# Rebalancing the last tiles' work: VectorE and ScalarE hand-offs, PE waits and the PSUM homes of the late logits

A Trainium2 kernel in raw Bass, reviewed for correctness before it was run.

## The reference

~~~python
import numpy as np
import jax
import jax.numpy as jnp
def _softmax(x, axis=-1):
    return jax.nn.softmax(x, axis=axis)
def _gelu(x):
    return jax.nn.gelu(x, approximate=True)
def _silu(x):
    return jax.nn.silu(x)
def _sigmoid(x):
    return jax.nn.sigmoid(x)
def _layernorm(x, axis=-1, eps=1e-05):
    m = jnp.mean(x, axis=axis, keepdims=True)
    v = jnp.var(x, axis=axis, keepdims=True)
    return (x - m) / jnp.sqrt(v + eps)
def _scatter_add(tgt, idx, src, axis=0):
    return tgt.at[idx].add(src)
def _segment_sum(src, seg, n):
    return jax.ops.segment_sum(src, seg, n)
kernel_name = 'mk_xattn_ffn_d1_seqx_r4_524858'
def setup_inputs(seed: int=0):
    np.random.seed(seed)
    _w = jnp.asarray
    def _rec_inputs():
        import jax
        import jax.numpy as jnp
        _rk = jax.random.key(seed)
        x = -0.000125 + 0.9999 * jax.random.normal(jax.random.fold_in(_rk, 1), (2, 1024, 256), jnp.float32)
        _lenS = 1024 - jax.random.randint(jax.random.fold_in(_rk, 7), (2,), 0, max(1, 1024 // 4) + 1, jnp.int32)
        _lenS2 = 77 - jax.random.randint(jax.random.fold_in(_rk, 8), (2,), 0, max(1, 77 // 4) + 1, jnp.int32)
        _ctx_768P = jax.random.normal(jax.random.fold_in(_rk, 11), (2, 16, 192), jnp.float32)
        _ctx_768c = jax.random.dirichlet(jax.random.fold_in(_rk, 511), 0.3 * jnp.ones((16,), jnp.float32), (2, 77))
        _ctx_768t = jnp.einsum('bsk,bkd->bsd', _ctx_768c, _ctx_768P)
        _ctx_768t = _ctx_768t * jax.lax.rsqrt(jnp.mean(jnp.square(_ctx_768t)) + 1e-12) * 0.953939
        ctx_768 = -0.000191848 + 0.999787 * (_ctx_768t + 0.3 * jax.random.normal(jax.random.fold_in(_rk, 611), (2, 77, 192), jnp.float32))
        return (x, ctx_768)
    x, ctx_768 = _rec_inputs()
    def _L0_xattn_setup():
        import jax, jax.numpy as jnp
        import numpy as np
        NUM_HEADS = 8
        DIM_HEAD = 128
        SCALE = DIM_HEAD ** (-0.25)
        key = jax.random.key(seed)
        ks = jax.random.split(key, 7)
        B, Tq, Dq = (8, 1024, 256)
        Tk, Dc = (256, 192)
        inner = NUM_HEADS * DIM_HEAD
        s = lambda d: 1.0 / np.sqrt(d)
        return {'x': jax.random.normal(ks[0], (B, Tq, Dq), jnp.float32), 'context': jax.random.normal(ks[1], (B, Tk, Dc), jnp.float32), 'Wq': jax.random.normal(ks[2], (Dq, inner), jnp.float32) * s(Dq), 'Wk': jax.random.normal(ks[3], (Dc, inner), jnp.float32) * s(Dc), 'Wv': jax.random.normal(ks[4], (Dc, inner), jnp.float32) * s(Dc), 'Wo': jax.random.normal(ks[5], (inner, Dq), jnp.float32) * s(inner), 'bo': jnp.zeros((Dq,), jnp.float32)}
    _L0_xattn_all = _L0_xattn_setup()
    _L0_xattn_in = {k: v for k, v in _L0_xattn_all.items() if k in ('Wq', 'Wk', 'Wv', 'Wo', 'bo')}
    del _L0_xattn_all
    def _L0_ffn_setup():
        import jax, jax.numpy as jnp
        import numpy as np
        D_MODEL = 256
        EXPERT_DIM = 128
        N_EXPERTS = 8
        TOP_K = 2
        def _sq_relu(h):
            return jnp.square(jax.nn.relu(h))
        key = jax.random.key(seed)
        ks = jax.random.split(key, 6)
        s = 0.02
        x = jax.random.normal(ks[0], (2, 512, D_MODEL), dtype=jnp.float32)
        Ws1 = jax.random.normal(ks[1], (D_MODEL, EXPERT_DIM), dtype=jnp.float32) * s
        Ws2 = jax.random.normal(ks[2], (EXPERT_DIM, D_MODEL), dtype=jnp.float32) * s
        W1 = jax.random.normal(ks[3], (N_EXPERTS, D_MODEL, EXPERT_DIM), dtype=jnp.float32) * s
        W2 = jax.random.normal(ks[4], (N_EXPERTS, EXPERT_DIM, D_MODEL), dtype=jnp.float32) * s
        Wr = jax.random.normal(ks[5], (D_MODEL, N_EXPERTS), dtype=jnp.float32) * s
        return {'x': x, 'Ws1': Ws1, 'Ws2': Ws2, 'W1': W1, 'W2': W2, 'Wr': Wr}
    _L0_ffn_all = _L0_ffn_setup()
    _L0_ffn_in = {k: v for k, v in _L0_ffn_all.items() if k in ('Ws1', 'Ws2', 'W1', 'W2', 'Wr')}
    del _L0_ffn_all
    return {'x': x, 'ctx_768': ctx_768, 'L0_xattn_Wq': _L0_xattn_in['Wq'], 'L0_xattn_Wk': _L0_xattn_in['Wk'], 'L0_xattn_Wv': _L0_xattn_in['Wv'], 'L0_xattn_Wo': _L0_xattn_in['Wo'], 'L0_xattn_bo': _L0_xattn_in['bo'], 'L0_ffn_Ws1': _L0_ffn_in['Ws1'], 'L0_ffn_Ws2': _L0_ffn_in['Ws2'], 'L0_ffn_W1': _L0_ffn_in['W1'], 'L0_ffn_W2': _L0_ffn_in['W2'], 'L0_ffn_Wr': _L0_ffn_in['Wr']}
def reference(x, ctx_768, L0_xattn_Wq, L0_xattn_Wk, L0_xattn_Wv, L0_xattn_Wo, L0_xattn_bo, L0_ffn_Ws1, L0_ffn_Ws2, L0_ffn_W1, L0_ffn_W2, L0_ffn_Wr):
    import jax
    import jax.numpy as jnp
    def _L0_xattn_ref(x, context, Wq, Wk, Wv, Wo, bo):
        import jax, jax.numpy as jnp
        import numpy as np
        NUM_HEADS = 8
        DIM_HEAD = 128
        SCALE = DIM_HEAD ** (-0.25)
        B, Tq, _ = x.shape
        Tk = context.shape[1]
        h, C = (NUM_HEADS, DIM_HEAD)
        q = (x @ Wq).reshape(B, Tq, h, C) * SCALE
        k = (context @ Wk).reshape(B, Tk, h, C) * SCALE
        v = (context @ Wv).reshape(B, Tk, h, C)
        attn = jax.nn.softmax(jnp.einsum('bqhc,bkhc->bhqk', q, k), axis=-1)
        out = jnp.einsum('bhqk,bkhc->bqhc', attn, v).reshape(B, Tq, h * C)
        return out @ Wo + bo
    def _L0_ffn_ref(x, Ws1, Ws2, W1, W2, Wr):
        import jax, jax.numpy as jnp
        import numpy as np
        D_MODEL = 256
        EXPERT_DIM = 128
        N_EXPERTS = 8
        TOP_K = 2
        def _sq_relu(h):
            return jnp.square(jax.nn.relu(h))
        shape = x.shape
        xf = x.reshape(-1, D_MODEL)
        out_shared = _sq_relu(xf @ Ws1) @ Ws2
        logits = xf @ Wr
        top_vals, top_idx = jax.lax.top_k(logits, TOP_K)
        rw = jax.nn.softmax(top_vals.astype(jnp.float32), axis=-1).astype(x.dtype)
        onehot = jax.nn.one_hot(top_idx, N_EXPERTS, dtype=x.dtype)
        prob = jnp.einsum('tk,tke->te', rw, onehot)
        prob = jnp.trunc(prob)
        h = _sq_relu(jnp.einsum('td,edf->tef', xf, W1))
        y = jnp.einsum('tef,efd->ted', h, W2)
        out_routed = jnp.einsum('ted,te->td', y, prob)
        return (out_shared + out_routed).reshape(shape)
    x = x + _L0_xattn_ref(_layernorm(x, axis=-1), ctx_768, L0_xattn_Wq, L0_xattn_Wk, L0_xattn_Wv, L0_xattn_Wo, L0_xattn_bo)
    x = x + _L0_ffn_ref(_layernorm(x, axis=-1), L0_ffn_Ws1, L0_ffn_Ws2, L0_ffn_W1, L0_ffn_W2, L0_ffn_Wr)
    return x
_drawn_inputs = setup_inputs
def setup_inputs(seed=0):
    import zlib
    import numpy as np
    out = dict(_drawn_inputs(seed))
    spreads = {'L0_xattn_bo': (0.0, 0.1)}
    factors = {}
    for name, (base, spread) in spreads.items():
        noise = np.random.default_rng([zlib.crc32(name.encode()), seed]).standard_normal(out[name].shape)
        drawn = base * np.exp(spread * noise) if base else spread * noise
        out[name] = jnp.asarray(drawn.astype(out[name].dtype))
    for name, factor in factors.items():
        out[name] = (out[name] * factor).astype(out[name].dtype)
    return out
~~~

## The kernel before

This version passed the check below.

Parts that the change does not touch are left out, as marked.

~~~python
from contextlib import ExitStack
import concourse.bass as bass
from concourse import mybir
from concourse.alu_op_type import AluOpType as ALU
F32 = mybir.dt.float32
F32R = mybir.dt.float32r
I32 = mybir.dt.int32
ACT = mybir.ActivationFunctionType
X = mybir.AxisListType.X
P = 128
EPS = 1e-5
def live(t, tiles):
    return not isinstance(t, int) or 0 <= t < tiles
def program(nc, x, x_t, ctx_p, wq_t, wk_p, wv_p, wo, bo, ws1, ws2, w1, w2, wr, out):
    B, TQ, D = x.shape
    TK = ctx_p.shape[2] // B
    H = wo.shape[0] // P
    HG = H // 2
    WB = wk_p.shape[2] // P
    E, _, FE = w1.shape
    DCH = D // P
    BK = B * TK
    HK = H * TK
    HALF = H // 2 * TK
    KC = -(-HK // P)
    KLAST = HK - (KC - 1) * P
    TILES = B * TQ // P
    TG = TILES // 4
    NL = FE + E
    SCALE2 = float(P) ** -0.5
    assert B == 2 and FE == P and TILES % 4 == 0 and HALF <= 512 and KC == 5 and DCH == 2
    GATE_STEPS = 5
    OPEN_FROM = 272.0
    WARM_UP = 9
    HALFP = P // 2
    assert WB == HG + 2 and HG == 4
    PB = (KC - 1) * P
    XO = PB
    LO = XO + D
    HO = LO + P
    assert PB == 512 and HO + P == 1024
    with ExitStack() as ctx:
        def sb(name, shape, dt=F32):
            return ctx.enter_context(nc.sbuf_tensor(name, shape, dt))
        def psum(name, shape):
            return ctx.enter_context(nc.psum_tensor(name, shape, F32))
        def sem(name):
            return ctx.enter_context(nc.semaphore(name))
# ... lines 49 to 186 left out
        last_ready = sem("last_ready")
        last_logits = sem("last_logits")
        relu_done, h2_ready = sem("relu_done"), sem("h2_ready")
        top_done, logits_done = sem("top_done"), sem("logits_done")
        gap_done = sem("gap_done")
        exp_part = sem("exp_part")
# ... lines 193 to 202 left out
        def last_columns(t):
            return P if isinstance(t, int) and (t < 2 or t == TILES - 1) else 2 * P
        LAST = TILES - 2
        def late(t):
            return isinstance(t, int) and t >= LAST
        def probs_of(t):
            return probs_first if isinstance(t, int) and t < 2 else probs
        def first_one(t):
            return isinstance(t, int) and t == 0
        def main_turned(t):
            return s_ps[:, 0, 0:PB] if first_one(t) else g_ps[:, 0:PB]
        def last_turned(t, n):
            return s_ps[:, 2, 0:n] if first_one(t) else g_ps[:, LO:LO + n]
        def pt_bank(t, par, c):
            if first_one(t):
                return s_ps[:, 0, c * P:(c + 1) * P]
            return s_ps[:, 2 * par, (c - 2) * P:(c - 1) * P] if late(t) and c >= 2 else g_ps[:, c * P:(c + 1) * P]
        def pt_count(t, pair):
            return LAST + 2 * (t - LAST) + pair + 1 if late(t) else t + 1
        def x1_of(t, par):
            return x1_end[:, par, :] if late(t) else x1_tr[:, par, :]
        late_hidden = {LAST - 1: f_ps[:, D:D + FE], LAST: o_ps[:, 0:FE], LAST + 1: g_ps[:, 0:FE]}
        late_row_banks = {LAST - 2: f_ps[:, 0:D], LAST - 1: s_ps[:, 0, 0:D], LAST: s_ps[:, 3, 0:D], LAST + 1: s_ps[:, 2, 0:D]}
        late_logit_bank = s_ps[:, 1, :]
        def hidden_units(t):
            return late_hidden[t] if isinstance(t, int) and t >= LAST - 1 else f_ps[:, D:D + FE]
        def h2_of(t, par):
            return h2_end[:, :] if isinstance(t, int) and t == TILES - 1 else h2[:, par, :]
        def late_logit_rows(t):
            return late_logit_bank[:, (t - LAST + 1) * E:(t - LAST + 2) * E]
        x_rows = x.rearrange("b (n p) d -> p n b d", p=P)
        out_rows = out.rearrange("b (n p) d -> p n b d", p=P)
        xt_rows = x_t.rearrange("(c p) (b n) -> p c b n", p=P, b=B)
        y_pairs = y_sb[:, :, :].rearrange("p (n b) d -> p n b d", b=B)
        x_pairs = x_sb[:, :, :].rearrange("p (n b) d -> p n b d", b=B)
        NB = TQ // P
        GB = NB // 4
        def pairs(eng, first, last, step):
            with eng.Fori(first // 2, last // 2) as j:
                for par in range(2):
                    step(2 * j + par, par)
        def wait_apart(eng, semaphore, count):
            eng.wait_ge(const_ready, 4)
            eng.wait_ge(semaphore, count)
        block = ctx.enter_context(nc.Block())
        @block.sync
        def _(sp):
# ... lines 250 to 269 left out
            load_x(0)
            sp.dma_start(wsr_sb[:, :, 0:FE], ws1.rearrange("(c p) f -> p c f", p=P)).then_inc(wsr_in, 16)
            sp.dma_start(wsr_sb[:, :, FE:NL], wr.rearrange("(c p) e -> p c e", p=P)).then_inc(wsr_in, 16)
            load_wv(0)
            load_wv(1)
# ... lines 275 to 308 left out
        def _(pe):
# ... lines 310 to 341 left out
            def make_ut():
                for h in range(H):
                    if h == 0:
                        pe.wait_ge(wo_in, 16)
                    if h < H // 2:
                        pe.wait_ge(vt_copied, h + 1)
                    else:
                        pe.wait_ge(ut_copied, h - H // 2 + 1)
                    for c in range(DCH):
# ... lines 351 to 353 left out
            def u_chunk(b, c, to):
                rows = P if c < KC - 1 else KLAST
                for d in range(DCH):
                    mm = pe.transpose(to[0:rows, d * P:(d + 1) * P], ut_sb[:, d, b, c * P:c * P + rows], ident[:, :])
                return mm
            def make_u(b, i):
                pe.wait_ge(ut_copied, {(0, 0): 5, (1, 0): 7, (0, 1): 7, (1, 1): 8}[b, i])
# ... lines 361 to 363 left out
            def scores(t, par, parts=((0, 0), (0, 1), (1, 0), (1, 1))):
                if parts[0] == (0, 0):
                    pe.wait_ge(xt_ready, t + 1)
                    if not isinstance(t, int) or t >= 2:
                        pe.wait_ge(exp_done, 2 * t - 2)
                for half, c in parts:
                    if isinstance(t, int) and t == 0 and c == 0:
                        pe.wait_ge(alo_ready, (H // 2, H)[half])
                    cols = slice(half * HALF, (half + 1) * HALF)
                    mm = three(s_ps[:, 2 * par + half, 0:HALF], xt_hi[:, par, c, :], xt_lo[:, par, c, :],
                               a_hi[:, c, par, cols], a_lo[:, c, par, cols], c == 0, c == DCH - 1)
                if parts[-1] == (1, 1):
                    mm.then_inc(s_ready, 1)
            def transposes(t, par):
                if live(t, TILES):
                    pe.wait_ge(probs_ready, 2 * t + 1)
                    for c in range(KC):
                        if (c + 1) * P > HALF and c * P <= HALF:
                            pe.wait_ge(probs_ready, 2 * t + 2)
                        if isinstance(t, int) and t == TILES - 1 and c == KC - 2:
                            pe.wait_ge(probs_last, 1)
                        to = pt_bank(t, par, c) if c < KC - 1 else last_turned(t, P)
                        mm = pe.transpose(to, probs_of(t)[:, par, c * P:(c + 1) * P], ident[:, :])
                        if c == KC - 2 or (late(t) and c == 1):
                            mm.then_inc(pt_done, 1)
                if live(t - 2, TILES) and not (isinstance(t, int) and t == TILES - 1):
                    pe.wait_ge(h2_ready, t - 1)
                    mm = pe.transpose(g_ps[:, HO:HO + P], h2[:, par, :], ident[:, :])
                return mm
            def transposes_x1(t, par, mm):
                if live(t - 1, TILES):
                    pe.wait_ge(x1_ready, t)
                    for c in range(DCH):
                        mm = pe.transpose(g_ps[:, XO + c * P:XO + (c + 1) * P],
                                          x1_of(t - 1, 1 - par)[:, c * P:(c + 1) * P], ident[:, :])
                mm.then_inc(g_done, 1)
            def ffn_rows(t):
                pe.wait_ge(ptlo_last, t + 1)
                return three(f_ps[:, 0:D], pt_hi[:, KC * P:], pt_lo[:, KC * P:], ws2_hi[:, :], ws2_lo[:, :], True, True)
            def ffn(t, par):
                pe.wait_ge(g_ready, t)
                if not isinstance(t, int) or t >= 2:
                    pe.wait_ge(logits_done, t - 1)
                if not isinstance(t, int) or t >= 3:
                    pe.wait_ge(y_ready, t - 2)
                for c in range(DCH):
                    mm = pe.matmul(f_ps[:, D:D + NL], g_sb[:, c * P:(c + 1) * P], wsr_c[:, c, :],
                                   start=c == 0, stop=c == DCH - 1)
                if live(t - 2, TILES):
                    mm = ffn_rows(t)
                mm.then_inc(f_ready, 1)
            def attention(t, par):
                pe.wait_ge(ptlo_ready, pt_count(t, 0))
                for c in range(KC):
                    if isinstance(t, int) and t < 2 and c % 2 == 0:
                        if c < KC - 1:
                            pe.wait_ge(ulo_ready[t], c // 2 + 1)
                        else:
                            pe.wait_ge(ulastlo_ready, 1)
                    if c == 2 and late(t):
                        pe.wait_ge(ptlo_ready, pt_count(t, 1))
                    if c == KC - 1:
                        pe.wait_ge(ptlo_last, t + 1)
                    k = slice(0, P if c < KC - 1 else KLAST)
                    mm = three(o_ps[:, 0:D], pt_hi[k, c * P:(c + 1) * P], pt_lo[k, c * P:(c + 1) * P],
                               u_hi[k, par, c, :], u_lo[k, par, c, :], c == 0, c == KC - 1)
# ... lines 430 to 460 left out
            for c in range(DCH):
                mm = pe.matmul(wmean_bank[:, 0:NL], mean_of[:, :], wsr_sb[:, c, :], start=c == 0, stop=c == DCH - 1)
            mm.then_inc(wmean_ready, 1)
            scores(0, 0, ((1, 0), (1, 1)))
# ... lines 465 to 476 left out
            for b in range(B):
                mm = u_chunk(b, KC - 1, last_bank[:, b * D:(b + 1) * D])
            mm.then_inc(ulast_ready, 1)
            pe.wait_ge(ptlo_last, 1)
            scores(3, 1, ((0, 0), (0, 1)))
            pe.wait_ge(ulo_ready[1], 1)
            attention(0, 0)
            pe.wait_ge(ulo_ready[1], 2)
            step(1, 1)
            pe.wait_ge(ws2lo_ready, 1)
            pairs(pe, 2, TILES - 2, step)
            def turned_hidden(t, x1_t):
                pe.wait_ge(g_ready, t + 1)
                for c in range(DCH):
                    mm = pe.matmul(late_hidden[t], wsr_c[:, c, 0:FE], x1_t[:, c * P:(c + 1) * P], start=c == 0, stop=c == DCH - 1)
                mm.then_inc(f_ready, 1)
            def late_logits(t, x1_t):
                for c in range(DCH):
                    mm = pe.matmul(late_logit_rows(t), x1_t[:, c * P:(c + 1) * P], wsr_c[:, c, FE:NL],
                                   start=c == 0, stop=c == DCH - 1)
                mm.then_inc(last_logits, 1)
            def late_rows(t):
                pe.wait_ge(h2_ready, t + 1)
                pe.matmul(late_row_banks[t], h2_of(t, t % 2), ws2_sb[:, :], start=True, stop=True).then_inc(last_ready, 1)
            transposes_x1(LAST, 0, transposes(LAST, 0))
            attention(LAST, 0)
            pe.wait_ge(g_ready, LAST)
            mm = transposes(LAST + 1, 1)
            pe.wait_ge(logits_done, LAST - 1)
            pe.wait_ge(y_ready, LAST - 2)
            turned_hidden(LAST - 1, g_sb)
            transposes_x1(LAST + 1, 1, mm)
            attention(LAST + 1, 1)
            pe.wait_ge(h2_ready, LAST)
            pe.matmul(f_ps[:, 0:D], pt_hi[:, KC * P:], ws2_hi[:, :], start=True, stop=False)
            pe.matmul(f_ps[:, 0:D], pt_lo[:, KC * P:], ws2_hi[:, :], start=False, stop=False)
            pe.matmul(f_ps[:, 0:D], pt_hi[:, KC * P:], ws2_lo[:, :], start=False, stop=True).then_inc(last_ready, 1)
            late_logits(LAST - 1, g_sb)
            transposes_x1(TILES, 0, None)
            turned_hidden(LAST, g_last)
            turned_hidden(LAST + 1, g_sb)
            late_rows(LAST - 1)
            late_rows(LAST)
            late_rows(LAST + 1)
            pe.wait_ge(logits_done, LAST)
            late_logits(LAST, g_last)
            late_logits(LAST + 1, g_sb)
            pe.wait_ge(gs, 1)
            pe.matmul(o_ps[0:1, 0:1], gap_sum[:, :], ones[:, :], start=True, stop=False)
# ... lines 526 to 531 left out
            with pe.If(any_open > 0):
                pe.wait_ge(w12_in, 32)
                with pe.Fori(0, TILES) as t:
                    pe.wait_ge(r_x, t + 1)
                    for c in range(DCH):
                        mm = pe.transpose(g_ps[:, c * P:(c + 1) * P], xn[:, c * P:(c + 1) * P], ident[:, :])
                    mm.then_inc(r_xt, 1)
                    pe.wait_ge(r_xtc, t + 1)
                    for e in range(E):
                        for c in range(DCH):
                            mm = pe.matmul(s_ps[:, e // 4, (e % 4) * P:(e % 4 + 1) * P], w1_sb[:, e, c, :], xnt[:, c, :],
                                           start=c == 0, stop=c == DCH - 1)
                    mm.then_inc(r_h, 1)
# ... lines 545 to 550 left out
        def _(act):
            def copy_pairs(t, par):
                for pair in range(2):
                    act.wait_ge(pt_done, pt_count(t, pair))
                    act.activation(pt_hi[:, 2 * pair * P:2 * (pair + 1) * P], (g_ps[:, 0:2 * P], s_ps[:, 2 * par, 0:2 * P])[pair],
                                   ACT.Copy).then_inc(pthi_ready, 1)
            def copy_x1(t, to):
                act.wait_ge(g_done, t + 1)
                act.activation(to[:, :], g_ps[:, XO:XO + D], ACT.Copy).then_inc(g_ready, 1)
            def copy_last(t):
                n = last_columns(t)
                act.activation(pt_hi[:, PB:PB + n], last_turned(t, n), ACT.Copy).then_inc(pthi_last, 1)
            def copy_transposes(t, par):
                act.wait_ge(pt_done, t + 1)
                act.activation(pt_hi[:, 0:PB], main_turned(t), ACT.Copy).then_inc(pthi_ready, 1)
                if live(t - 1, TILES):
                    copy_x1(t, g_sb)
# ... lines 568 to 598 left out
            for g in range(H // 2):
                act.wait_ge(kt_ready, g + 1)
                act.activation(kt_sb[:, 2 * g:2 * g + 2, :].rearrange("p h n -> p (h n)"), s_ps[:, g, 0:2 * BK],
                               ACT.Copy, scale=SCALE2).then_inc(kt_copied, 1)
                if g == 0:
# ... lines 604 to 622 left out
                hi_of_u(b, i)
            act.wait_ge(ulast_ready, 1)
            act.activation(u_hi[0:KLAST, :, KC - 1, :], last_bank[0:KLAST, :].rearrange("p (b d) -> p b d", b=B),
                           ACT.Copy).then_inc(ulasthi_ready, 1)
            hi_of_u(1, 1)
            act.wait_ge(ws2_in, 16)
            act.activation(ws2_hi[:, :], ws2_sb[:, :], ACT.Copy).then_inc(ws2hi_ready, 1)
            step(1, 1)
            pairs(act, 2, TILES - 2, step)
            def scaled_rows(t):
                act.wait_ge(last_ready, t - LAST + 3)
                act.wait_ge(rvar2_done, t + 1)
                act.activation(y_part[:, t % 2, :], late_row_banks[t], ACT.Identity, scale=rvar2[:, t:t + 1]).then_inc(part_ready, 1)
            copy_pairs(LAST, 0)
            exps(LAST + 1, 1, 1)
            copy_pairs(LAST + 1, 1)
            relu(LAST - 1, 1)
            copy_x1(LAST + 1, g_last)
            copy_last(LAST + 1)
            scaled_rows(LAST - 2)
            copy_x1(TILES, g_sb)
            relu(LAST, 0)
            relu(LAST + 1, 1)
            scaled_rows(LAST - 1)
            act.wait_ge(y_late, 1)
            act.dma_start(out_rows[:, NB - 1, 0, :], y_sb[:, LAST, :]).then_inc(y_out, 16)
            act.wait_ge(y_pool, 2)
            act.dma_start(out_rows[:, NB - 2, 1, :], y_sb[:, LAST - 1, :]).then_inc(y_out, 16)
            act.wait_ge(gs, GATE_STEPS)
            any_open = act.value_load(flag[0:1, 0:1], min_val=0, max_val=1)
            with act.If(any_open > 0):
                act.wait_ge(gate_ready, 3)
                act.activation(gap_e[:, :], gap_s[:, :], ACT.Exp).then_inc(gate_ready, 1)
                with act.Fori(0, TILES) as t:
                    act.wait_ge(r_xt, t + 1)
                    act.activation(xnt, g_ps[:, 0:D].rearrange("p (c n) -> p c n", c=DCH), ACT.Copy).then_inc(r_xtc, 1)
                    act.wait_ge(r_h, t + 1)
                    for i in range(2):
                        a = act.activation(hr[:, 4 * i:4 * i + 4, :].rearrange("p e n -> p (e n)"), s_ps[:, i, :], ACT.Relu)
                    a.then_inc(r_relu, 1)
        @block.gpsimd
        def _(pool):
            def turned_x(t, par):
                if isinstance(t, int) and t % (2 * GB) == 0:
                    pool.wait_ge(xt_in[t // (2 * GB)], 32)
                if not isinstance(t, int) or t >= 2:
                    pool.wait_ge(s_ready, t - 1)
                src = xt_sb[:, :, par, bass.ds((t // 2) * P if isinstance(t, int) else block_col(t, par), P)]
                if isinstance(t, int) and t < 2:
                    pool.tensor_copy(xt_hi[:, par, :, :], src).then_inc(xthi_first, 1)
                    pool.wait_ge(xthi_first, t + 1)
                else:
                    pool.tensor_copy(xt_hi[:, par, :, :], src).then_inc(xthi_done, 1)
                    wait_apart(pool, xthi_done, t - 1)
                pool.tensor_tensor(xt_lo[:, par, :, :], src, xt_hi[:, par, :, :].bitcast(F32), ALU.subtract).then_inc(xt_ready, 1)
            def block_col(t, par):
                return (t - par) * (P // 2)
            def rstd_first(t):
                pool.wait_ge(var1_done, t + 1)
                pool.tensor_tensor(rstd1[:, t:t + 1], var1[:, t:t + 1], pow_neg[:, 0:1], ALU.pow).then_inc(rstd1_done, 1)
            def rstd_x(i):
                pool.wait_ge(var1_done, 2 * i + 2)
                at = bass.ds(2 * i, 2)
                pool.tensor_tensor(rstd1[:, at], var1[:, at], pow_neg[:, :], ALU.pow).then_inc(rstd1_done, 1)
            def normalise(t, par, half):
                pool.wait_ge(recip_ready, 2 * t + half + 1)
# ... lines 689 to 727 left out
            pool.wait_ge(ws2hi_ready, 1)
            pool.tensor_tensor(ws2_lo[:, :], ws2_sb[:, :], ws2_hi[:, :].bitcast(F32), ALU.subtract).then_inc(ws2lo_ready, 1)
            for i in range(1, 4):
                pool.wait_ge(xt_in[i], 32)
# ... lines 732 to 755 left out
        def _(dve):
# ... lines 757 to 775 left out
            def maxima(t, par):
                dve.wait_ge(s_ready, t + 1)
                dve.tensor_reduce(row_max[:, par, :].rearrange("p (i h) -> p i h", i=2),
                                  s_ps[:, 2 * par:2 * par + 2, 0:HALF].rearrange("p i (h k) -> p i h k", k=TK),
                                  X, ALU.max).then_inc(max_done, 1)
            def neg_maxima(t, par):
                if isinstance(t, int) and t < TG:
                    dve.wait_ge(rstd1_done, t + 1)
                dve.wait_ge(max_done, t + 1)
                dve.tensor_scalar(neg_max[:, par, :], row_max[:, par, :], rstd1[:, bass.ds(t, 1)], -1.0,
                                  ALU.mult, ALU.mult).then_inc(negmax_ready, 1)
            def reciprocals(t, par, half):
                dve.wait_ge(exp_done, 2 * t + half + 1)
                hs = slice(half * H // 2, (half + 1) * H // 2)
                dve.reciprocal(recip[:, par, hs], sums[:, par, hs]).then_inc(recip_ready, 1)
            def lo_of_transposes(t, par):
                if late(t):
                    for pair in range(2):
                        at = slice(2 * pair * P, 2 * (pair + 1) * P)
                        dve.wait_ge(pthi_ready, pt_count(t, pair))
                        dve.tensor_tensor(pt_lo[:, at], (g_ps[:, 0:2 * P], s_ps[:, 2 * par, 0:2 * P])[pair], pt_hi[:, at].bitcast(F32),
                                          ALU.subtract).then_inc(ptlo_ready, 1)
                    return
                dve.wait_ge(pthi_ready, t + 1)
                dve.tensor_tensor(pt_lo[:, 0:PB], main_turned(t), pt_hi[:, 0:PB].bitcast(F32),
                                  ALU.subtract).then_inc(ptlo_ready, 1)
            def lo_of_last(t, par):
                dve.wait_ge(pthi_last, t + 1)
                n = last_columns(t)
                dve.tensor_tensor(pt_lo[:, PB:PB + n], last_turned(t, n), pt_hi[:, PB:PB + n].bitcast(F32),
                                  ALU.subtract).then_inc(ptlo_last, 1)
            def attended(t, par):
                dve.wait_ge(o_ready, t + 1)
                dve.wait_ge(xb_ready, t + 1)
                if not isinstance(t, int) or 2 <= t < LAST:
                    dve.wait_ge(x1_kept, 8 * (t - par))
                dve.tensor_tensor(x1_of(t, par), o_ps[:, 0:D], xb_sb[:, par, :], ALU.add).then_inc(x1_ready, 1)
            def squares(t, par):
                dve.wait_ge(relu_done, t + 1)
                dve.tensor_tensor(h2_of(t, par), hidden_units(t), h_relu[:, par, :], ALU.mult).then_inc(h2_ready, 1)
            def top_logits(t, par):
                if isinstance(t, int) and t >= LAST - 1:
                    dve.wait_ge(last_logits, 1 if t < LAST else 3)
                    rows = late_logit_rows(t)
                else:
                    wait_apart(dve, f_ready, t + 1)
                    rows = f_ps[:, D + FE:D + NL]
                dve.max(top8[:, par, :], rows).then_inc(top_done, 1)
                if not late(t):
                    dve.tensor_copy(logits[:, t, :], rows).then_inc(logits_done, 1)
            def logit_gap(t, par):
                dve.wait_ge(top_done, t + 1)
                dve.tensor_scalar(gap[:, bass.ds(t, 1)], top8[:, par, 1:2], top8[:, par, 0:1], None, ALU.subtract).then_inc(gap_done, 1)
            def result(t, par):
                if late(t):
                    dve.wait_ge(last_ready, t - LAST + 3)
                    rows = late_row_banks[t]
                    x1_rows = x1_of(t, par)
                else:
                    dve.wait_ge(f_ready, t + 2)
                    rows = f_ps[:, 0:D]
                    dve.wait_ge(x1_kept, 8 * (t - par) + 16)
                    x1_rows = x1_sb[:, t, :]
                dve.wait_ge(rvar2_done, t + 1)
                dve.scalar_tensor_tensor(out=y_sb[:, t, :], in0=rows, scalar=rvar2[:, bass.ds(t, 1)],
                                         in1=x1_rows, op0=ALU.mult, op1=ALU.add).then_inc(y_late if late(t) else y_ready, 1)
            def step(t, par, ahead=None):
                lo_of_transposes(t, par)
                if live(t - 1, TILES):
                    stats_x1(t - 1, 1 - par)
# ... lines 846 to 853 left out
                if ahead:
                    aggregate_x(t + ahead, par)
                last_one = isinstance(t, int) and t == LAST - 1
                if not last_one:
                    reciprocals(t + 1, 1 - par, 1)
                if live(t - 1, TILES):
                    variance_x1(t - 1, 1 - par)
                neg_maxima(t + 2, par)
                if last_one:
                    reciprocals(t + 1, 1 - par, 1)
                if ahead:
                    variance_x(t + ahead, par)
                if live(t - 1, TILES):
                    rvar_x1(t - 1, 1 - par)
                    squares(t - 1, 1 - par)
                    top_logits(t - 1, 1 - par)
                attended(t, par)
                if live(t - 1, TILES):
                    logit_gap(t - 1, 1 - par)
                if live(t - 2, TILES):
                    result(t - 2, par)
                reciprocals(t + 2, par, 0)
            def all_stats_x(t, par):
                stats_x(t, par)
                dve.wait_ge(bn1_done, t + 1)
                aggregate_x(t, par)
                variance_x(t, par)
            def lo_of_u(b, i):
                dve.wait_ge(uhi_ready[b], i + 1)
                at = (slice(None), b, slice(2 * i, 2 * i + 2), slice(None))
                dve.tensor_tensor(u_lo[at], u_bank[b, i][:, :].rearrange("p (c d) -> p c d", c=2), u_hi[at].bitcast(F32),
                                  ALU.subtract).then_inc(ulo_ready[b], 1)
            dve.memset(mean_of[:, :], 1.0 / D).then_inc(fill_ready, 1)
            dve.memset(ones[:, :], 1.0).then_inc(fill_ready, 1)
            dve.memset(probs[:, :, HK:KC * P], 0.0).then_inc(fill_ready, 1)
            dve.memset(probs_first[:, :, HK:KC * P], 0.0).then_inc(fill_ready, 1)
            def mean_of_wq(i, first, heads, count):
                hs = slice(first, first + heads)
                dve.wait_ge(wq_in[i], 16)
                dve.tensor_reduce(wq_mean[:, 0, hs], wqt_sb[:, hs, :], X, ALU.add).then_inc(wqs, 1)
                dve.wait_ge(wqs, count)
                dve.tensor_scalar(wq_mean[:, 1, hs], wq_mean[:, 0, hs], -1.0 / D, None, ALU.mult).then_inc(wqs, 1)
            def lo_of_a(h):
                dve.wait_ge(ahi_ready, h + 1)
                at = (slice(None), slice(None), slice(None), slice(h * TK, (h + 1) * TK))
                dve.tensor_tensor(a_lo[at], a_banks[h][:, 0:DCH * BK].rearrange("p (c b k) -> p c b k", c=DCH, b=B),
                                  a_hi[at].bitcast(F32), ALU.subtract).then_inc(alo_ready, 1)
            mean_of_wq(0, 0, 1, 1)
            mean_of_wq(0, 1, 1, 3)
# ... lines 903 to 906 left out
            dve.wait_ge(wmean_ready, 1)
            dve.tensor_tensor(wsr_c[:, :, :], wsr_sb[:, :, :],
                              wmean_bank[:, 0:NL].unsqueeze(1).broadcast_to([P, DCH, NL]), ALU.subtract).then_inc(wsr_ready, 1)
            dve.wait_ge(x_in[0], 32)
            all_stats_x(0, 0)
# ... lines 912 to 917 left out
            all_stats_x(3, 1)
            reciprocals(0, 0, 0)
            reciprocals(0, 0, 1)
            maxima(2, 0)
            neg_maxima(2, 0)
            for h in range(H):
# ... lines 924 to 926 left out
                if h == 2:
                    reciprocals(1, 1, 0)
                if h == 5:
                    reciprocals(1, 1, 1)
            lo_of_transposes(0, 0)
            lo_of_last(0, 0)
            reciprocals(2, 0, 0)
            for b, i in ((0, 0), (1, 0), (0, 1)):
                lo_of_u(b, i)
            dve.wait_ge(ulasthi_ready, 1)
            dve.tensor_tensor(u_lo[0:KLAST, :, KC - 1, :], last_bank[0:KLAST, :].rearrange("p (b d) -> p b d", b=B),
                              u_hi[0:KLAST, :, KC - 1, :].bitcast(F32), ALU.subtract).then_inc(ulastlo_ready, 1)
            dve.wait_ge(x_in[1], 32)
            lo_of_u(1, 1)
            all_stats_x(4, 0)
            attended(0, 0)
            step(1, 1, TG)
            dve.wait_ge(x_in[2], 32)
            dve.wait_ge(x_in[3], 32)
            with dve.Fori(1, (TILES - TG) // 2) as j:
                dve.wait_ge(rstd1_done, j + TG)
                for par in range(2):
                    step(2 * j + par, par, TG)
            dve.wait_ge(rstd1_done, TILES // 2 + 2)
            for t in range(TILES - 4, LAST):
                step(t, t % 2)
            def part_reciprocals(first, semaphore, count):
                dve.wait_ge(semaphore, count)
                hs = slice(first, first + 2)
                dve.reciprocal(recip[:, 1, hs], sums[:, 1, hs]).then_inc(recip_ready, 1)
            lo_of_transposes(LAST, 0)
            dve.wait_ge(g_done, LAST + 1)
            dve.tensor_copy(pt_hi[:, PB:PB + 2 * P], g_ps[:, LO:LO + 2 * P]).then_inc(pthi_last, 1)
            lo_of_last(LAST, 0)
            part_reciprocals(H // 2, exp_part, 1)
            dve.tensor_copy(g_sb[:, :], g_ps[:, XO:XO + D]).then_inc(g_ready, 1)
            part_reciprocals(H - 2, exp_done, 2 * TILES)
            dve.wait_ge(recip_ready, 2 * TILES + 1)
            rows = probs[:, 1, HALF + 2 * TK:HK].rearrange("p (h k) -> p h k", k=TK)
            dve.tensor_tensor(rows, rows, recip[:, 1, H - 2:H].unsqueeze(2).broadcast_to([P, 2, TK]),
                              ALU.mult).then_inc(probs_last, 1)
            attended(LAST, 0)
            lo_of_transposes(LAST + 1, 1)
            stats_x1(LAST - 1, 1)
            squares(LAST - 1, 1)
            aggregate_x1(LAST - 1, 1)
            lo_of_last(LAST + 1, 1)
            stats_x1(LAST, 0)
            variance_x1(LAST - 1, 1)
            aggregate_x1(LAST, 0)
            rvar_x1(LAST - 1, 1)
# ... lines 978 to 988 left out
            dve.wait_ge(gap_early, 1)
            dve.tensor_tensor(gap_var[:, 0:LAST], gap_sq[:, 0:LAST], rvar2[:, 0:LAST], ALU.mult).then_inc(gap_early, 1)
            squares(LAST, 0)
            dve.wait_ge(gap_early, 2)
            dve.tensor_reduce(gap_sum[:, :], gap_var[:, 0:LAST], X, ALU.add).then_inc(gs, 1)
            squares(LAST + 1, 1)
            result(LAST, 0)
            result(LAST + 1, 1)
            for t in (LAST, LAST + 1):
                top_logits(t, t % 2)
                logit_gap(t, t % 2)
                dve.wait_ge(gap_done, t + 1)
                dve.scalar_tensor_tensor(out=gap_var[:, t:t + 1], in0=gap[:, t:t + 1], scalar=rvar2[:, t:t + 1],
                                         in1=gap[:, t:t + 1], op0=ALU.mult, op1=ALU.mult).then_inc(gs, 1)
            for t in (LAST, LAST + 1):
                dve.tensor_copy(logits[:, t, :], late_logit_rows(t)).then_inc(logits_done, 1)
            dve.wait_ge(gs, GATE_STEPS - 1)
            dve.tensor_scalar(flag[:, :], o_ps[0:1, 0:1], OPEN_FROM, None, ALU.is_ge).then_inc(gs, 1)
            dve.wait_ge(gs, GATE_STEPS)
            any_open = dve.value_load(flag[0:1, 0:1], min_val=0, max_val=1)
            with dve.If(any_open > 0):
                dve.wait_ge(x1_kept, 16 * (NB - 1))
                dve.wait_ge(x1_end_kept, 16)
                dve.wait_ge(y_pool, 2)
                dve.wait_ge(gate_ready, 2)
                dve.tensor_tensor(gap_s[:, :], gap[:, :], rstd2[:, :], ALU.mult).then_inc(gate_ready, 1)
                dve.wait_ge(gate_ready, 4)
                dve.tensor_scalar(gate[:, :], gap_e[:, :], 1.0, 1.0, ALU.add, ALU.is_le).then_inc(gate_ready, 1)
                dve.wait_ge(gate_ready, 5)
                with dve.Fori(0, TILES) as t:
                    dve.bn_stats(r_bn[:, :], x1_sb[:, t, :]).then_inc(r_dve, 1)
                    dve.tensor_reduce(gate_max[:, :], logits[:, t, :], X, ALU.max).then_inc(r_dve, 1)
                    dve.wait_ge(r_dve, 11 * t + 2)
                    dve.tensor_scalar(gate_e[:, :], logits[:, t, :], gate_max[:, 0:1], gate[:, bass.ds(t, 1)],
                                      ALU.is_equal, ALU.mult).then_inc(r_dve, 1)
                    dve.bn_aggr(r_mv[:, :], r_bn[:, :]).then_inc(r_dve, 1)
                    dve.wait_ge(r_dve, 11 * t + 4)
                    dve.tensor_scalar(xn, x1_sb[:, t, :], r_mv[:, 0:1], rstd2[:, bass.ds(t, 1)],
                                      ALU.subtract, ALU.mult).then_inc(r_x, 1)
                    dve.wait_ge(r_relu, t + 1)
                    dve.tensor_tensor(hr[:, :, :], hr[:, :, :], hr[:, :, :], ALU.mult).then_inc(r_hc, 1)
# ... lines 1030 to 1037 left out
                    acc.then_inc(r_acc, 1)
    return nc
def kernel(x, ctx_768, L0_xattn_Wq, L0_xattn_Wk, L0_xattn_Wv, L0_xattn_Wo, L0_xattn_bo,
           L0_ffn_Ws1, L0_ffn_Ws2, L0_ffn_W1, L0_ffn_W2, L0_ffn_Wr):
# ... lines 1042 to 1062 left out
    ins = [nc.dram_tensor(name, a.shape, mybir.dt.from_np(a.dtype), kind="ExternalInput").ap() for name, a in arrays.items()]
    out = nc.dram_tensor("out", x.shape, mybir.dt.from_np(x.dtype), kind="ExternalOutput").ap()
# ... lines 1065 to 1068 left out
~~~

## The change

The change shortens the tail of the kernel, where the last two tiles leave the software pipeline. ScalarE takes over the copy of the turned x1 of tile `LAST - 1`, `copy_x1(LAST, g_sb)`. VectorE moves one `result` and one `reciprocals` into gaps where it would otherwise wait. PE's wait for that x1 copy moves down to the single transpose that shares its bank. The last tile's logits get another PSUM bank, so the maximum of tile `LAST` can start before the final logits matmul has finished.

~~~diff
--- before.py
+++ after.py
@@ -222,15 +222,13 @@
         def x1_of(t, par):
             return x1_end[:, par, :] if late(t) else x1_tr[:, par, :]
         late_hidden = {LAST - 1: f_ps[:, D:D + FE], LAST: o_ps[:, 0:FE], LAST + 1: g_ps[:, 0:FE]}
         late_row_banks = {LAST - 2: f_ps[:, 0:D], LAST - 1: s_ps[:, 0, 0:D], LAST: s_ps[:, 3, 0:D], LAST + 1: s_ps[:, 2, 0:D]}
-        late_logit_bank = s_ps[:, 1, :]
+        late_logits_of = {LAST - 1: s_ps[:, 1, 0:E], LAST: s_ps[:, 1, E:2 * E], LAST + 1: f_ps[:, 0:E]}
         def hidden_units(t):
             return late_hidden[t] if isinstance(t, int) and t >= LAST - 1 else f_ps[:, D:D + FE]
         def h2_of(t, par):
             return h2_end[:, :] if isinstance(t, int) and t == TILES - 1 else h2[:, par, :]
-        def late_logit_rows(t):
-            return late_logit_bank[:, (t - LAST + 1) * E:(t - LAST + 2) * E]
         x_rows = x.rearrange("b (n p) d -> p n b d", p=P)
         out_rows = out.rearrange("b (n p) d -> p n b d", p=P)
         xt_rows = x_t.rearrange("(c p) (b n) -> p c b n", p=P, b=B)
         y_pairs = y_sb[:, :, :].rearrange("p (n b) d -> p n b d", b=B)
@@ -381,8 +379,10 @@
                         if (c + 1) * P > HALF and c * P <= HALF:
                             pe.wait_ge(probs_ready, 2 * t + 2)
                         if isinstance(t, int) and t == TILES - 1 and c == KC - 2:
                             pe.wait_ge(probs_last, 1)
+                        if isinstance(t, int) and t == TILES - 1 and c == KC - 1:
+                            pe.wait_ge(g_ready, LAST)
                         to = pt_bank(t, par, c) if c < KC - 1 else last_turned(t, P)
                         mm = pe.transpose(to, probs_of(t)[:, par, c * P:(c + 1) * P], ident[:, :])
                         if c == KC - 2 or (late(t) and c == 1):
                             mm.then_inc(pt_done, 1)
@@ -491,17 +491,16 @@
                     mm = pe.matmul(late_hidden[t], wsr_c[:, c, 0:FE], x1_t[:, c * P:(c + 1) * P], start=c == 0, stop=c == DCH - 1)
                 mm.then_inc(f_ready, 1)
             def late_logits(t, x1_t):
                 for c in range(DCH):
-                    mm = pe.matmul(late_logit_rows(t), x1_t[:, c * P:(c + 1) * P], wsr_c[:, c, FE:NL],
+                    mm = pe.matmul(late_logits_of[t], x1_t[:, c * P:(c + 1) * P], wsr_c[:, c, FE:NL],
                                    start=c == 0, stop=c == DCH - 1)
                 mm.then_inc(last_logits, 1)
             def late_rows(t):
                 pe.wait_ge(h2_ready, t + 1)
                 pe.matmul(late_row_banks[t], h2_of(t, t % 2), ws2_sb[:, :], start=True, stop=True).then_inc(last_ready, 1)
             transposes_x1(LAST, 0, transposes(LAST, 0))
             attention(LAST, 0)
-            pe.wait_ge(g_ready, LAST)
             mm = transposes(LAST + 1, 1)
             pe.wait_ge(logits_done, LAST - 1)
             pe.wait_ge(y_ready, LAST - 2)
             turned_hidden(LAST - 1, g_sb)
@@ -634,8 +633,9 @@
                 act.wait_ge(rvar2_done, t + 1)
                 act.activation(y_part[:, t % 2, :], late_row_banks[t], ACT.Identity, scale=rvar2[:, t:t + 1]).then_inc(part_ready, 1)
             copy_pairs(LAST, 0)
             exps(LAST + 1, 1, 1)
+            copy_x1(LAST, g_sb)
             copy_pairs(LAST + 1, 1)
             relu(LAST - 1, 1)
             copy_x1(LAST + 1, g_last)
             copy_last(LAST + 1)
@@ -787,15 +787,17 @@
             def reciprocals(t, par, half):
                 dve.wait_ge(exp_done, 2 * t + half + 1)
                 hs = slice(half * H // 2, (half + 1) * H // 2)
                 dve.reciprocal(recip[:, par, hs], sums[:, par, hs]).then_inc(recip_ready, 1)
+            def lo_of_pair(t, par, pair):
+                at = slice(2 * pair * P, 2 * (pair + 1) * P)
+                dve.wait_ge(pthi_ready, pt_count(t, pair))
+                dve.tensor_tensor(pt_lo[:, at], (g_ps[:, 0:2 * P], s_ps[:, 2 * par, 0:2 * P])[pair], pt_hi[:, at].bitcast(F32),
+                                  ALU.subtract).then_inc(ptlo_ready, 1)
             def lo_of_transposes(t, par):
                 if late(t):
-                    for pair in range(2):
-                        at = slice(2 * pair * P, 2 * (pair + 1) * P)
-                        dve.wait_ge(pthi_ready, pt_count(t, pair))
-                        dve.tensor_tensor(pt_lo[:, at], (g_ps[:, 0:2 * P], s_ps[:, 2 * par, 0:2 * P])[pair], pt_hi[:, at].bitcast(F32),
-                                          ALU.subtract).then_inc(ptlo_ready, 1)
+                    lo_of_pair(t, par, 0)
+                    lo_of_pair(t, par, 1)
                     return
                 dve.wait_ge(pthi_ready, t + 1)
                 dve.tensor_tensor(pt_lo[:, 0:PB], main_turned(t), pt_hi[:, 0:PB].bitcast(F32),
                                   ALU.subtract).then_inc(ptlo_ready, 1)
@@ -814,10 +816,10 @@
                 dve.wait_ge(relu_done, t + 1)
                 dve.tensor_tensor(h2_of(t, par), hidden_units(t), h_relu[:, par, :], ALU.mult).then_inc(h2_ready, 1)
             def top_logits(t, par):
                 if isinstance(t, int) and t >= LAST - 1:
-                    dve.wait_ge(last_logits, 1 if t < LAST else 3)
-                    rows = late_logit_rows(t)
+                    dve.wait_ge(last_logits, t - LAST + 2)
+                    rows = late_logits_of[t]
                 else:
                     wait_apart(dve, f_ready, t + 1)
                     rows = f_ps[:, D + FE:D + NL]
                 dve.max(top8[:, par, :], rows).then_inc(top_done, 1)
@@ -869,8 +871,10 @@
                     top_logits(t - 1, 1 - par)
                 attended(t, par)
                 if live(t - 1, TILES):
                     logit_gap(t - 1, 1 - par)
+                if last_one:
+                    return
                 if live(t - 2, TILES):
                     result(t - 2, par)
                 reciprocals(t + 2, par, 0)
             def all_stats_x(t, par):
@@ -953,14 +957,16 @@
             def part_reciprocals(first, semaphore, count):
                 dve.wait_ge(semaphore, count)
                 hs = slice(first, first + 2)
                 dve.reciprocal(recip[:, 1, hs], sums[:, 1, hs]).then_inc(recip_ready, 1)
-            lo_of_transposes(LAST, 0)
+            lo_of_pair(LAST, 0, 0)
+            reciprocals(LAST + 1, 1, 0)
+            lo_of_pair(LAST, 0, 1)
             dve.wait_ge(g_done, LAST + 1)
             dve.tensor_copy(pt_hi[:, PB:PB + 2 * P], g_ps[:, LO:LO + 2 * P]).then_inc(pthi_last, 1)
             lo_of_last(LAST, 0)
             part_reciprocals(H // 2, exp_part, 1)
-            dve.tensor_copy(g_sb[:, :], g_ps[:, XO:XO + D]).then_inc(g_ready, 1)
+            result(LAST - 3, 1)
             part_reciprocals(H - 2, exp_done, 2 * TILES)
             dve.wait_ge(recip_ready, 2 * TILES + 1)
             rows = probs[:, 1, HALF + 2 * TK:HK].rearrange("p (h k) -> p h k", k=TK)
             dve.tensor_tensor(rows, rows, recip[:, 1, H - 2:H].unsqueeze(2).broadcast_to([P, 2, TK]),
@@ -1000,9 +1006,9 @@
                 dve.wait_ge(gap_done, t + 1)
                 dve.scalar_tensor_tensor(out=gap_var[:, t:t + 1], in0=gap[:, t:t + 1], scalar=rvar2[:, t:t + 1],
                                          in1=gap[:, t:t + 1], op0=ALU.mult, op1=ALU.mult).then_inc(gs, 1)
             for t in (LAST, LAST + 1):
-                dve.tensor_copy(logits[:, t, :], late_logit_rows(t)).then_inc(logits_done, 1)
+                dve.tensor_copy(logits[:, t, :], late_logits_of[t]).then_inc(logits_done, 1)
             dve.wait_ge(gs, GATE_STEPS - 1)
             dve.tensor_scalar(flag[:, :], o_ps[0:1, 0:1], OPEN_FROM, None, ALU.is_ge).then_inc(gs, 1)
             dve.wait_ge(gs, GATE_STEPS)
             any_open = dve.value_load(flag[0:1, 0:1], min_val=0, max_val=1)
~~~

## The check

The check is the build for the chip, then a run in the instruction-level simulator with its race detector on. The run must end, and the outputs must be finite and agree with the reference within bounds. The ways it can end:

A. it passes
B. a data race: two accesses to the same memory (SBUF, PSUM or DRAM) that nothing orders, a PSUM bank conflict among them
C. a semaphore race: a wait that different increments can meet, or an increment or clear that is not ordered with a wait and can change what the wait sees
D. deadlock or hang: instructions wait on each other for ever, whether the build finds the cycle, the simulator stops, or the run times out
E. NaN or inf turns up in an output or on the way
F. wrong values: finite, but they differ from the reference by more than the check allows
G. a read of memory that was never written or still holds another tile's data, or an access out of bounds
H. the build refuses the kernel: no space, an operand or instruction that the hardware rules do not allow, or a check of the builder such as low-precision accumulation
I. the chip stops the program with an error

## The review, before the run

Sizes: TILES=16, LAST=14, KC=5, HALF=308. `g_ps` covers two banks: columns 0:512 (g0) and 512:1024 (g1, holding XO, LO and HO).

**Bank g1 at tile 14 (least trusted).** `copy_x1(LAST, g_sb)` makes ScalarE read XO after `g_done` 15. VectorE waits for the same `g_done` 15 and reads LO and HO in `dve.tensor_copy(pt_hi[:, PB:PB + 2 * P], ...)`, then LO and HO again in `lo_of_last(LAST, 0)`. No semaphore orders the two engines. Before the change VectorE did all three reads.
- Both sides only read, and the columns are disjoint (512:768 against 768:1024), so no bytes race.
- The Trainium skill's PSUM page says ScalarE and VectorE reads of one bank and quadrant also collide on silicon.
- ScalarE arrives after four exps and VectorE after about three 256-column operations, so overlap is possible. A detector that counts read against read would report it.

**PE against bank g1.** In `transposes(15)`, chunks 0 and 1 go to g0, and chunks 2 and 3 to `s_ps[:, 2]`. Only chunk 4 writes g1, behind the new `pe.wait_ge(g_ready, LAST)`. VectorE's g1 reads are closed by `ptlo_last` 15 in `attention(LAST, 0)`. Safe.

**g_ready and g_sb.** ScalarE's steps leave `g_ready` at 13. The three late copies make it 14, 15 and 16, now all from one engine. `turned_hidden(13)` waits for 14. The old reader of `g_sb`, `ffn(13)`, precedes the transposes that raise `g_done` to 15. Safe.

**Moved result(11).** It waits for `f_ready` 13, which `ffn(13)` gives. PE touches `f_ps` again only after `pe.wait_ge(y_ready, LAST - 2)`, which is 12, the count this result gives. ScalarE's next read of that bank, `relu(13)`, needs the matmul after that wait. The `x1_kept` wait is 8*10+16=96, which `attended(13)` had already required, so a pair-6 DMA in flight adds no new ambiguity.

**Moved reciprocals(15, half 0).** `recip_ready` still runs 30, 31, 32, 33 on VectorE. From the visible pipeline, `exp_done` 31 should come from ScalarE's step 13, before `copy_pairs(LAST, 0)`. The preceding `lo_of_pair` needs only the first half of tile 14's probabilities, hence only `recip_ready` 29. No cycle.

**Deadlock.** PE's `transposes(15)` needs `probs_ready` 31 and 32, `probs_last` and `g_ready` 14. `probs_last` follows `result(11)` on VectorE, which needs nothing from `transposes(15)`. ScalarE performs `copy_x1(LAST)` before it waits for `pt_done` 17. The early return in `step(13)` comes after `attended` and `logit_gap`, so `x1_ready` 14 still arrives.

**Late logits in f_ps[:, 0:8].** The old reader is `scaled_rows(LAST - 2)`. On ScalarE it precedes `relu(15)`, which gives `relu_done` 16. `squares(15)` then gives `h2_ready` 16, and `late_rows(15)` waits for that before the new write. This relies on in-order completion within an engine, as the existing groups that increment only on their last instruction do. `squares(13)` was closed earlier by `h2_ready` 14. No other accumulation group is open in the bank.

**last_logits.** The waits are 1, 2 and 3 for tiles 13, 14 and 15, and PE increments in that order. While VectorE reads tile 14 in `s_ps[:, 1]`, PE writes bank f. `late_logits(14)` still waits for `logits_done` 14.

**Shapes and numerics.** Each logits slice is 8 columns inside one bank. ScalarE's Copy into `g_sb` is what every earlier tile used. The new slices are written before they are read. All visible uses of `late_logit_rows` are replaced.

Only the shared reads of g1 stay open. They involve no write, and a detector that needs at least one write will accept them.

A 0.60, B 0.28, C 0.02, D 0.04, E 0.01, F 0.02, G 0.01, H 0.01, I 0.01

Forecast: A

## The result

The version failed with a data race.

~~~text
PsumBankConflict: PSUM bank conflict (core 0): DVE READ(g_ps) and the earlier Activation READ(g_ps) both use PSUM bank 5, partitions 0-31, and nothing orders them: the earlier instruction is Activation instruction #210 and engine DVE is only synchronized with Activation instructions through #205. Two engines may not access one 2048-byte PSUM bank within the same 32-partition quadrant at the same time, reads included and whether or not their bytes overlap (here partitions 0-127 on Activation and 0-127 on DVE): the bank is one single-ported RAM per partition and the hardware does not arbitrate. On trn2 the NEFF runs to completion and NRT reports TRAINIUM_NC_ERROR_TYPE_PSUM_COLLISION (NRT_EXEC_COMPLETED_WITH_ERR, code 1004), a colliding read can return corrupted data and a colliding Activation or DVE write is mostly dropped; measured for every pairing of a PE write, an Activation read or write and a DVE read or write in one block, clean across quadrants and across banks. Order the two with a semaphore wait, or put them on different banks. (neuron-cc's scheduler fences such pairs, in a pass concourse does not run; Tile serializes the accesses to each PSUM bank.)
Prior Instruction I-884 : ACT Activation wait:S[g_done]>=15 out=[dt.float32@g_sb_set:[[256, 128], [1, 256]]] in=[dt.float32@g_ps_set+512:[[1024, 128], [1, 256]], 0, 1, 0] func=ActivationFunctionType.Copy  update:S[g_ready]++1
Current Instruction I-1549 : DVE TensorCopy wait:S[g_done]>=15 out=[dt.float32r@pt_hi_set+512:[[768, 128], [1, 256]]] in=[dt.float32@g_ps_set+768:[[1024, 128], [1, 256]]]  update:S[pthi_last]++1
~~~

## The repair

A later version passed the same check. Against the failing version:

~~~diff
--- before.py
+++ after.py
@@ -628,18 +628,19 @@
             act.activation(ws2_hi[:, :], ws2_sb[:, :], ACT.Copy).then_inc(ws2hi_ready, 1)
             step(1, 1)
             pairs(act, 2, TILES - 2, step)
             def scaled_rows(t):
                 act.wait_ge(last_ready, t - LAST + 3)
                 act.wait_ge(rvar2_done, t + 1)
                 act.activation(y_part[:, t % 2, :], late_row_banks[t], ACT.Identity, scale=rvar2[:, t:t + 1]).then_inc(part_ready, 1)
             copy_pairs(LAST, 0)
             exps(LAST + 1, 1, 1)
+            act.wait_ge(ptlo_last, LAST + 1)
             copy_x1(LAST, g_sb)
             copy_pairs(LAST + 1, 1)
             relu(LAST - 1, 1)
             copy_x1(LAST + 1, g_last)
             copy_last(LAST + 1)
             scaled_rows(LAST - 2)
             copy_x1(TILES, g_sb)
             relu(LAST, 0)
             relu(LAST + 1, 1)
~~~

## Why

The fault is one hand-off between ScalarE and VectorE in the second bank of `g_ps`. `g_ps` has 1024 float32 columns. Columns 512:1024 are one 2048-byte bank, the one the tool calls bank 5, and they hold XO (512:768), LO and HO (768:1024).

For tile 14 (`LAST`), PE fills that bank and `transposes_x1` raises `g_done` to 15. In the version before, VectorE made all of the next reads:
- `dve.tensor_copy(pt_hi[:, PB:PB + 2 * P], g_ps[:, LO:LO + 2 * P])`
- `lo_of_last(LAST, 0)`
- `dve.tensor_copy(g_sb[:, :], g_ps[:, XO:XO + D])`

One engine's in-order queue kept them apart.

The change deletes the last of these and adds `copy_x1(LAST, g_sb)` on ScalarE. That copy waits only for `act.wait_ge(g_done, t + 1)`, which is 15. VectorE's copy into `pt_hi` waits for `dve.wait_ge(g_done, LAST + 1)`, also 15. Both are released by the same PE increment and neither waits for the other. The tool prints both instructions with `wait:S[g_done]>=15`, at offsets 512 and 768 of `g_ps`.

Nothing earlier helps. VectorE's last wait on ScalarE before this point is the `pthi_ready` wait of `lo_of_pair(LAST, 0, 1)`, for `pt_count(14, 1)` = 16. The second copy in `copy_pairs(LAST, 0)` meets it. After that copy, ScalarE still runs `exps(LAST + 1, 1, 1)` and then `copy_x1`. This fits the message: VectorE is synchronized through ScalarE instruction #205, and the read is #210. The body of `exps` is left out, so the four instructions between are not counted from code.

The columns are disjoint and no write is involved. The checker still reports the pair, because its rule is per bank and 32-partition quadrant, "reads included and whether or not their bytes overlap".

The repair is one line, `act.wait_ge(ptlo_last, LAST + 1)`, placed before `copy_x1(LAST, g_sb)`. `ptlo_last` rises once per tile, so 15 means that `lo_of_last(LAST, 0)` has finished. That instruction itself waits for `pthi_last` 15, which the VectorE copy of LO and HO raises. ScalarE's read therefore starts only after both VectorE reads of the bank. It also covers `lo_of_last(LAST, 0)`, a second pair that was just as unordered though the message names only the first.

This is a cure: it adds a real order and silences nothing. It adds no cycle. In code order VectorE reaches `lo_of_last(LAST, 0)` needing `exp_done` 31, `pthi_ready` 16 and `g_done` 15. The first two come from ScalarE work before the new wait and the third from PE before `transposes(LAST + 1, 1)`. The repaired version ran to the end.

The rest of the change was kept as it was and passed with the repair:
- the new homes of the late logits
- the `last_logits` counts
- the moved `result` and `reciprocals`
- the early return in `step`
- PE's `g_ready` wait moved down to the last chunk

None of it takes part in this fault.

The evidence does not show whether, or how far, the two reads overlapped in time. The message says that nothing orders them, not when each ran. Nor does it show how much of the intended time saving remains once ScalarE waits for VectorE.

## On a chip

It can do harm on a chip if the two reads overlap. The Trainium skill's PSUM page reports that a ScalarE read and a VectorE read in one bank and quadrant, disjoint columns included, raised `PSUM_COLLISION` on every execute of its campaign (status 1004), and that colliding readers mostly got wrong data, here `g_sb` or `pt_hi`. Whether these two would meet in this kernel on silicon is not run.

## The review in hindsight

The review found the exact pair, named it least trusted and wrote that "No semaphore orders the two engines". It then forecast A, with B at 0.28. The step that went wrong is: "They involve no write, and a detector that needs at least one write will accept them." That the detector needs a write was assumed; nothing supported it.

The review had itself cited the rule that such reads collide on silicon, and ending B of the check names a PSUM bank conflict. With these, two equal waits on `g_done` 15 and no other edge were enough to decide for B.

The code also pointed that way. In `lo_of_last`, VectorE's read of this bank waits for `pthi_last`. In the late code before the change, either VectorE raised it itself, for tile 14, or ScalarE's `copy_last` raised it after ScalarE's own reads, for tile 15. The bank was handed over by a semaphore or kept on one engine. The added `copy_x1` was the first visible read to drop that. The line "so no bytes race" was true but used the wrong unit: the hazard goes by bank and quadrant.

The other paths the review closed fit the later pass, which kept those lines.

## What to carry to other kernels

When a PSUM read moves from one engine to another, list every other access to that 2 KiB bank that could run near it and, for each pair on different engines, find the semaphore that orders the two, reads against reads included. Two engines that wait for the same producer count are released together, and that orders neither against the other. Disjoint columns do not help; check that each such pair is kept apart by bank, by quadrant, by running on one engine, or by a wait, direct or through a third engine's wait and increment, that covers the other engine's last access to the bank.
